# A change to a kernel

A Trainium2 kernel in raw Bass. Each change is traced through the code before it is run; then its result is given, and at the end why.

## The inputs

From the reference program:

~~~python
kernel_name = 'mk_early_fusion_d2_tok_img256_r4_729ce2'
~~~

The reference program's inputs, by name, type and shape:

~~~text
x: float32 [32, 64, 64, 3]
txt: float32 [32, 128, 64]
L0_tok_fc0_w: float32 [3, 32]
L0_tok_fc0_b: float32 [32]
L0_tok_sw0: float32 [32, 32, 20, 20]
L0_tok_cw0: float32 [32, 32]
L0_tok_cb0: float32 [32]
L0_tok_sw1: float32 [32, 32, 20, 20]
L0_tok_cw1: float32 [32, 32]
L0_tok_cb1: float32 [32]
L0_tok_sw2: float32 [32, 32, 20, 20]
L0_tok_cw2: float32 [32, 32]
L0_tok_cb2: float32 [32]
L0_tok_sw3: float32 [32, 32, 20, 20]
L0_tok_cw3: float32 [32, 32]
L0_tok_cb3: float32 [32]
L0_tok_fc1_w: float32 [32, 64]
L0_tok_fc1_b: float32 [64]
L0_tok_fc2_w: float32 [64, 1]
L0_tok_fc2_b: float32 [1]
L0_attn_W_ih: float32 [64, 64]
L0_attn_W_hh: float32 [64, 64]
L0_attn_b_ih: float32 [64]
L0_attn_b_hh: float32 [64]
L0_ffn_gate_w: float32 [64, 8]
L0_ffn_gate_b: float32 [8]
L0_ffn_w1: float32 [8, 64, 256]
L0_ffn_b1: float32 [8, 256]
L0_ffn_w2: float32 [8, 256, 64]
L0_ffn_b2: float32 [8, 64]
L1_attn_Wq: float32 [512, 64]
L1_attn_Wk: float32 [64, 64]
L1_attn_Wv: float32 [64, 64]
L1_attn_Wo: float32 [64, 512]
L1_ffn_Wq_pk: float32 [64, 512]
L1_ffn_pk_keys: float32 [2, 64, 8, 32]
L1_ffn_Wq: float32 [64, 512]
L1_ffn_keys_table: float32 [32768, 64]
L1_ffn_values_table: float32 [32768, 64]
L1_ffn_Wo: float32 [512, 64]
~~~

## The kernel

This version passes the check below. Parts that the changes do not touch are left out, as marked.

~~~python
import numpy as np
import concourse.bass as bass
from concourse import mybir
from contextlib import ExitStack
F32 = mybir.dt.float32
I32 = mybir.dt.int32
U32 = mybir.dt.uint32
ALU = mybir.AluOpType
ACT = mybir.ActivationFunctionType
AX = mybir.AxisListType
B, SIDE, WID, MODES, LAYERS = 32, 64, 32, 20, 4
Q4 = 4
GB = 1
GROUPS = B // (Q4 * GB)
POS = SIDE * SIDE
ROWQ = POS // 512
CHUNKS = MODES // Q4
# ... lines 18 to 20 left out
F_T = ROWQ + CHUNKS
I_T = CHUNKS + ROWQ
T_LAYER = GB * (F_T + I_T)
# ... lines 24 to 26 left out
T_GROUP = LAYERS * T_LAYER + GB * ROWQ
CREDIT = 2
def fourier_constants():
# ... lines 30 to 32 left out
    f1 = np.zeros((2, SIDE, 2, MODES, 2))
    for a in range(2):
        f1[a, :, a, :, 0], f1[a, :, a, :, 1] = cos, -sin
    f2 = np.zeros((SIDE, 2, MODES, 2))
# ... lines 37 to 39 left out
    g3 = np.zeros((MODES, 2, SIDE, 2))
# ... lines 41 to 43 left out
    g4 = np.zeros((2, MODES, 2, 2, SIDE))
# ... lines 45 to 48 left out
SEQ, D = 192, 64
PAIRS = B // 2
TOK = 2 * SEQ
NT3 = TOK // 128
E, FF, CAP = 8, 256, 960
H, TOPK, NK = 8, 16, 64
# ... lines 55 to 60 left out
LOOKUPS = [(h, 4, 0, NC20) for h in (0, 4)] + [(h, 2, 8, NC50) for h in (0, 2, 4, 6)]
# ... lines 62 to 72 left out
def query_pairs():
    at = {}
# ... lines 75 to 82 left out
def number(plan, name, k):
    at = 0
    bank = next(b for n, b, _ in plan if n == name)
    for n, b, c in plan:
        if n == name:
            return bank, at + k
        if b == bank:
            at += c
def total(plan, bank):
    return sum(c for _, b, c in plan if b == bank)
# ... lines 93 to 99 stand in the diff
         "back": [3.5] * 3 + [2.6] * 4 + [2.2] * 3 + [7] * 7 + [4], "keep_x": [2], "rows": [1] * NT3 * H, "ahead": [1] * H, "hold": [1]}
STEPS.update({s + "1": STEPS[s + "0"] for s in ("forward", "mix", "inverse")})
BACK_IN = 3
U1 = 11
def when(section, mark):
    return float(np.interp(mark, range(len(STEPS[section]) + 1), np.cumsum([0] + STEPS[section])))
def weave(engine, chains, begun):
    ends = [sum(when(s, b) - when(s, a) for s, a, b in chain) for chain in chains]
    at = [0.0] * len(chains)
    left = [list(chain) for chain in chains]
    while any(left):
        first = None
# ... lines 112 to 127 left out
def whole(*sections):
    return [(s, 0, len(STEPS[s])) for s in sections]
LAYER_0, LAYER_1 = (tuple(s + str(n) for s in ("forward", "mix", "inverse")) for n in range(2))
def a_round(begin=(), layers=True, end=(), front=True, rows=True, back=True):
    tokenizer = [[*begin, *LAYER_0], ["forward1", "mix1", "inverse1", *end]] if layers else [[], []]
    turned = [("back", 0, BACK_IN)] if back else []
    return ([] if front else [[turned]]) + [
            [turned + whole("rnn", "moe", "att", "pk") if front else [], whole(*tokenizer[0]), whole("hold") + [("rows", 0, U1)] if rows else []],
            [whole("top") if front else [], [("back", BACK_IN, len(STEPS["back"]))] if back else [], whole(*tokenizer[1]),
# ... lines 137 to 143 stand in the diff
    beside = [[whole("rnn", "moe", "att", "pk"), whole(*LAYER_0), [("rows", H, 2 * H)]],
              [whole("top"), whole(*LAYER_1, "tokens"), [("rows", 2 * H, NT3 * H)]],
              [whole("keep_x")]]
    return alone, beside
HALF = POS // 2
def early_fusion(nc, xT, fc0, sw, cwb, fc1, fc2, f1, f2, g3, g4, txt, wrnn, brnn, gw, w1, w2, b2, wq, wk, wv, wot, wpk, keysT, wq5, wo5,
                 table, ident_in, tri_in, iota_in, eight_in, hbase_in, later_in, out):
    tok = nc.dram_tensor("tokens", (B, POS), F32, kind="Internal").ap()
    ctx = ExitStack()
    with ctx:
        sb = lambda n, s, d=F32: ctx.enter_context(nc.sbuf_tensor(n, s, d))
        sem = lambda n: ctx.enter_context(nc.semaphore(n))
        TP = [ctx.enter_context(nc.psum_tensor(f"TP{i}", [128, 512], F32)) for i in range(2)]
        MM = [ctx.enter_context(nc.psum_tensor(f"MM{i}", [128, 512], F32)) for i in range(2)]
        PB = [ctx.enter_context(nc.psum_tensor(f"PB{i}", [128, 512], F32)) for i in range(4)]
        IMG = sb("IMG", [128, GB, POS])
        U = sb("U", [128, SIDE * 2 * MODES])
        COORDS = U[0:Q4 * 3, 0:HALF]
        ROW = U[0:Q4, 0:HALF]
        TURN = sb("TURN", [128, 2, 512])
        FHID = TURN
        SPEC = sb("SPEC", [128, Q4, KWQ])
        SW = sb("SW", [128, 2, HM, SIDE_BY_SIDE * WID])
        CONV = sb("CONV", [128, 129])
        F1, F2, G3, G4 = (sb(n, s) for n, s in (("F1", [128, 80]), ("F2", [128, 40]), ("G3", [40, 128]), ("G4", [80, 128])))
        FW0 = sb("FW0", [Q4 * 3, 128]); FB0 = sb("FB0", [128, 1])
        FW1 = sb("FW1", [128, 2, 128]); FB1 = sb("FB1", [128, 1])
        FW2 = sb("FW2", [128, 2, 4]); FB2 = sb("FB2", [4, 1])
# ... lines 172 to 175 left out
        ID = sb("IDB", [128, 128]); TRI = sb("TRI", [128, 128]); ONES = sb("ONES", [128, 128])
# ... lines 177 to 179 left out
        SEARCH = sb("SEARCH", [128, 1600])
# ... lines 181 to 188 left out
        C50, CI, CR = (SEARCH[:, 400 * n:400 * n + 400].rearrange("p (h c) -> p h c", h=H) for n in range(3))
        FV = sb("FV", [128, H, TOPK]); FP = sb("FP", [128, H, TOPK], U32); PF = sb("PF", [128, H, TOPK]); EQ = SEARCH[:, 800:1600]
        FS = sb("FS", [128, H, TOPK]); S8 = sb("S8", [128, 2, H])
        IDX = sb("IDX", [128, NT3, H, TOPK], I32); WT = sb("WT", [128, NT3, H, TOPK]); XK = sb("XK", [128, NT3, D]); NT2 = sb("NT2", [128, TOK]); NTK = NT2[64:128, :]
        XC = sb("XC", [128, NT3, D]); NTC = NT2[0:64, :]
        GATH = sb("GATH", [128, RING, TOPK, 2 * D]); KV = sb("KV", [128, NT3, 2, H, D])
        Q5 = AREA2[:, :].rearrange("p (c n s q) -> p c n s q", c=H // 2, n=6, s=2); KVT = sb("KVT", [128, H, TOK]); VW = AREA3[:, :].rearrange("p (t h d) -> p t h d", t=NT3, h=H)
        P5 = AREA1[:, 3072:4608].rearrange("p (s h t) -> p s h t", s=2, h=4); NM5 = sb("NM5", [128, 2, 4]); DEN5 = sb("DEN5", [128, 2, 4]); PT = AREA4[:, :].rearrange("p (s n) -> p s n", s=3)
        OUTB = sb("OUTB", [128, NT3, D])
# ... lines 198 to 208 stand in the diff
        passed = {x: sem(f"{x}_passed") for x in ("PE", "DVE", "Pool")}
        block = ctx.enter_context(nc.Block())
        def fence(e):
            e.sem_inc(passed[str(e.engine).split(".")[-1]], 1)
        def event(name, it, k):
            return S[name], (it + 1) * PER[name] + k
# ... lines 215 to 217 left out
        def emptied(kind, it, name, k=0):
            b, n = number(PLANS[kind], name, k)
            return empt[kind, b], (it + 1) * total(PLANS[kind], b) + n + 1
# ... lines 221 to 225 left out
        def credits(e, names, banks=()):
            for n in names: e.sem_inc(S[n], PER[n])
            for k, b in banks:
                e.sem_inc(full[k, b], total(PLANS[k], b)); e.sem_inc(empt[k, b], total(PLANS[k], b))
# ... lines 230 to 243 stand in the diff
                e.dma_start(SW[32 * a:32 * a + 32, n % 2, :, WID * (a % SIDE_BY_SIDE):WID * (a % SIDE_BY_SIDE) + WID],
                            sw[bass.ds((l * CHUNKS + n // 2) * 128 + 32 * a, 32), HM * WID * (n % 2):HM * WID * (n % 2 + 1)].rearrange("i (m o) -> i m o", o=WID)).then_inc(sw_in[n % 2], 16)
        def sp_forward(e, g, l):
            yield 0
            e.wait_ge(mm_full, CREDIT + mm_layer(g, l))
            sp_half(e, l, 0)
            sp_half(e, l, 1)
            e.wait_ge(mm_out, CREDIT + mm_layer(g, l))
# ... lines 252 to 255 left out
        def sp_mix(e, g, l):
            for c in range(1, CHUNKS):
                yield c - 0.8
                e.wait_ge(sw_used, (g * LAYERS + l) * CHUNKS + c)
                sp_half(e, l, 2 * c)
                yield c - 0.4
                e.wait_ge(mm_full, CREDIT + mm_layer(g, l) + GB * F_T + c)
                sp_half(e, l, 2 * c + 1)
        def sp_tokens(e, g):
            for n in range(2 * GB):
# ... lines 266 to 271 stand in the diff
                if n % (ROWQ // 2) == 0:
                    e.wait_ge(coords_in, g * (2 * GB * 16) + 16 * (n // (ROWQ // 2)) + 16)
                c = n % (ROWQ // 2)
                p = mm_slot(e, mm_group(g), n)
                fence(e)
                e.matmul(p[:, :], FW0[:, :], COORDS[:, 512 * c:512 * c + 512], start=True, stop=True).then_inc(mm_full, 1)
        def mm_slot(e, base, n):
            e.wait_ge(mm_out, CREDIT + base + n - 1)
            return MM[n % 2]
        def tp_slot(e, base, n):
            e.wait_ge(tp_out, CREDIT + base + n - 1)
            return TP[n % 2]
        def t_forward(e, g, l, q):
            tb, mb = tp_layer(g, l) + q * F_T, mm_layer(g, l) + q * F_T
            def turn(c):
# ... lines 287 to 289 left out
                m.then_inc(tp_full, 1)
            def along_w(c):
                e.wait_ge(tp_out, CREDIT + tb + c + 1)
# ... lines 293 to 295 left out
                m.then_inc(mm_full, 1)
            yield 0
            if q == 0:
                e.wait_ge(mm_out, CREDIT + mb)
# ... lines 300 to 306 left out
            e.wait_ge(mm_out, CREDIT + mb + ROWQ)
            Uv = U[:, :].rearrange("p (k m) -> p k m", k=MODES)
            def turn2(i):
# ... lines 310 to 312 left out
                m.then_inc(tp_full, 1)
# ... lines 314 to 325 left out
        def t_mix(e, g, l):
            mb = mm_layer(g, l) + GB * F_T
# ... lines 328 to 344 left out
        def t_inverse(e, g, l, q):
            tb = tp_layer(g, l) + GB * F_T + q * I_T
            mb = mm_layer(g, l) + GB * F_T + CHUNKS + q * I_T
# ... lines 348 to 360 left out
            e.wait_ge(mm_out, CREDIT + mb)
# ... lines 362 to 368 left out
            e.wait_ge(mm_out, CREDIT + mb + CHUNKS)
            if q == 0:
                e.wait_ge(conv_in, (g * LAYERS + l) * 128 + 128)
            def turn4(c):
# ... lines 373 to 375 left out
                m.then_inc(tp_full, 1)
            def back_w(c):
                p = mm_slot(e, mb, CHUNKS + c)
                e.matmul(p[:, :], CONV[:, 0:128], IMG[:, q, 512 * c:512 * c + 512], start=True, stop=False, skip_group_check=True)
                e.wait_ge(tp_out, CREDIT + tb + CHUNKS + c + 1)
                for j in range(4):
                    m = e.matmul(p[:, 128 * j:128 * j + 128], TURN[0:80, (CHUNKS + c) % 2, 128 * j:128 * j + 128], G4[:, :], start=False, stop=True, skip_group_check=True)
                m.then_inc(mm_full, 1)
# ... lines 384 to 389 left out
        def t_tokens(e, g):
            mb, tb = mm_last(g), tp_last(g)
            yield 0
            e.wait_ge(mm_out, CREDIT + mb)
            for n in range(GB * ROWQ):
                yield n
                q, c = n // ROWQ, n % ROWQ
                for pr in range(2):
                    p = mm_slot(e, mb, 2 * n + pr)
                    e.matmul(p[:, :], FW1[:, pr, :], IMG[:, q, 512 * c:512 * c + 512], start=True, stop=True).then_inc(mm_full, 1)
                t = tp_slot(e, tb, n)
                yield n + 0.7
                for pr in range(2):
                    e.wait_ge(mm_out, CREDIT + mb + 2 * n + pr + 1)
# ... lines 404 to 409 stand in the diff
        def a_forward(e, g, l, q):
            mb = mm_layer(g, l) + q * F_T
            Uf = U[:, :].rearrange("p (k h r) -> p h k r", k=MODES, r=2)
            for c in range(ROWQ):
# ... lines 414 to 418 left out
        def a_mix(e, g, l):
            mb = mm_layer(g, l) + GB * F_T
# ... lines 421 to 424 left out
        def a_inverse(e, g, l, q):
            mb = mm_layer(g, l) + GB * F_T + CHUNKS + q * I_T
# ... lines 427 to 433 left out
        def a_coords(e, g):
            for n in range(GB * ROWQ):
                yield n + 0.5
                evac(e, mm_group(g), n, IMG[:, n // ROWQ, 512 * (n % ROWQ):512 * (n % ROWQ) + 512], (slice(None), slice(None)), ACT.Identity, bias=FB0[:, :])
        def a_tokens(e, g):
            for n in range(GB * ROWQ):
                yield n + 0.4
# ... lines 441 to 446 stand in the diff
        def swapped(e, base, n, slot, rows):
            e.wait_ge(tp_full, CREDIT + base + n + 1)
            e.tensor_copy(TURN[0:rows, slot, :].rearrange("p (x y c) -> p y x c", x=Q4, y=Q4),
                          TP[n % 2][0:rows, :].rearrange("p (y x c) -> p y x c", x=Q4, y=Q4)).then_inc(tp_out, 1)
        def v_forward(e, g, l, q):
            tb, mb = tp_layer(g, l) + q * F_T, mm_layer(g, l) + q * F_T
            for c in range(ROWQ):
                yield c - 0.3 if c else 0.1
                e.wait_ge(mm_full, CREDIT + mb + c - 1)
                copy(e, tb, c, TURN[:, c % 2, :], 128, 512)
            for i in range(CHUNKS):
                yield ROWQ + i - 0.3 if i else ROWQ + 0.1
                e.wait_ge(mm_full, CREDIT + mb + ROWQ + i - 1)
                swapped(e, tb, ROWQ + i, i % 2, 128)
        def v_inverse(e, g, l, q):
            tb = tp_layer(g, l) + GB * F_T + q * I_T
            mb = mm_layer(g, l) + GB * F_T + CHUNKS + q * I_T
            for i in range(CHUNKS):
                yield i - 0.3 if i else 0.1
                e.wait_ge(mm_full, CREDIT + mb + i - 1)
                swapped(e, tb, i, i % 2, 40)
            for c in range(ROWQ):
                yield CHUNKS + c - 0.3 if c else CHUNKS + 0.1
                e.wait_ge(mm_full, CREDIT + mb + CHUNKS + c - 1)
                copy(e, tb, CHUNKS + c, TURN[0:80, (CHUNKS + c) % 2, :], 80, 512)
        def v_tokens(e, g):
            for n in range(GB * ROWQ):
# ... lines 474 to 499 stand in the diff
                e.dma_start(d, s, **k).then_inc(const_in, 16); n[0] += 1
            e.wait_ge(mask_rows, 2)
            load(WRNN[:, :], wrnn)
            for i in range(2): load(BRNN[64:128, i:i + 1], brnn[i, :].rearrange("(a b) -> a b", b=1))
# ... lines 504 to 513 left out
            for p in range(2):
                for h in range(H):
                    load(KB[32 * (h % 4):32 * (h % 4) + 32, 2 * p + h // 4, 64 * (h % 4):64 * (h % 4) + 64], keysT[(p * H + h) * 32:(p * H + h) * 32 + 32, :])
            assert n[0] == NLOADS, n[0]
        NLOADS = 1 + 2 + 15 + E + 24 + 8 + 16
# ... lines 519 to 525 stand in the diff
                e.dma_start(d, s).then_inc(S["x_in"], 16)
        def sp_back(e, i):
            yield 17.2
            e.wait_ge(*event("out_sb", i, 1))
            e.dma_start(out[bass.ds(i * TOK, TOK), :].rearrange("(t p) d -> p t d", p=128), OUTB[:, :, :]).then_inc(S["stored"], 16)
# ... lines 531 to 537 stand in the diff
                    e.indirect_dma_start(GATH[:, r, k, :], None, table, bass.IndirectOffsetOnAxis(IDX[:, u // H, u % H, k:k + 1], 0)).then_inc(gath[r], 16)
        def bc(ap, n):
            return ap.rearrange("p (t o) -> p t o", o=1).to_broadcast([ap.shape[0], ap.shape[1], n])
        def normalize(e):
            total, var, y, a, half, c = (ST[:, i, :] for i in range(6))
            yield 0
            e.drain()
            e.tensor_reduce(total, X[:, :, :], AX.X, ALU.add); e.drain()
            e.scalar_tensor_tensor(N[:, :, :], bc(total, D), -1.0 / D, X[:, :, :], ALU.mult, ALU.add); e.drain()
            yield 1
            e.tensor_tensor(TMP[:, :, :], N[:, :, :], N[:, :, :], ALU.mult); e.drain()
            e.tensor_reduce(var, TMP[:, :, :], AX.X, ALU.add); e.drain()
            e.tensor_scalar(var, var, 1.0 / D, EPS, ALU.mult, ALU.add); e.drain()
            yield 2
            e.tensor_scalar(a.bitcast(I32), var.bitcast(I32), 1, None, ALU.logical_shift_right)
            e.tensor_scalar(half, var, -0.5, None, ALU.mult); e.drain()
            e.tensor_scalar(y.bitcast(I32), a.bitcast(I32), -1.0, float(0x5F3759DF), ALU.mult, ALU.add); e.drain()
            for k in range(4):
                if k == 1: yield 3
                e.tensor_tensor(c, y, y, ALU.mult); e.drain()
                e.tensor_tensor(c, c, half, ALU.mult); e.drain()
                e.scalar_tensor_tensor(y, c, 1.5, y, ALU.add, ALU.mult); e.drain()
            e.tensor_tensor(N[:, :, :], N[:, :, :], bc(y, D), ALU.mult).then_inc(S["normed"], 1)
        def v_rnn(e, j):
            yield 0
            e.wait_ge(*event("x_in", j, 80))
            fence(e)
            yield from normalize(e)
            yield 7.6
            e.wait_ge(*filled("front", j, "rnn_back"))
            e.tensor_tensor(X[:, :, :], X[:, :, :], PB[2][:, 0:192].rearrange("p (t d) -> p t d", d=D), ALU.add).then_inc(empt["front", 2], 1)
        def v_moe(e, j):
# ... lines 570 to 575 left out
            e.tensor_tensor(LG[:, :, :], L, bc(m, E), ALU.subtract).then_inc(empt["front", 1], 1)
            e.wait_ge(*emptied("front", j, "gate"))
            fence(e)
            e.drain().then_inc(S["shifted"], 1)
# ... lines 580 to 591 left out
            e.tensor_copy(NTR[96:96 + E, :], PB[0][0:E, 0:TOK]).then_inc(empt["front", 0], 1)
            yield 6.5
            e.wait_ge(*filled("front", j, "place"))
            e.tensor_tensor(LG[:, :, :], PB[1][:, 0:24].rearrange("p (t e) -> p t e", e=E), OH[:, :, :], ALU.mult).then_inc(empt["front", 1], 1)
# ... lines 596 to 605 left out
            e.tensor_tensor(Y[:, :, :], PB[1][:, 0:192].rearrange("p (t d) -> p t d", d=D), bc(sc, D), ALU.mult).then_inc(empt["front", 1], 1); e.drain()
# ... lines 607 to 614 left out
        def v_att(e, j):
# ... lines 616 to 626 left out
            def finish(b):
                e.wait_ge(*emptied("front", j, "scoreB", 3 * b + 2)); e.wait_ge(*emptied("front", j, "scoreA", 3 * b + 2))
                e.reciprocal(DEN[:, 12 * b:12 * b + 12], DEN[:, 12 * b:12 * b + 12]); e.drain()
                e.tensor_tensor(WON[:, :, :].rearrange("p (a c) d -> p a c d", a=3),
                                WOT[:, :, :].rearrange("p (a c) d -> p a c d", a=3),
                                DEN[:, 12 * b:12 * b + 12].rearrange("p (a c o) -> p a c o", a=3, o=1).to_broadcast([128, 3, 4, D]),
                                ALU.mult).then_inc(S["rden"], 1)
# ... lines 634 to 636 left out
                e.tensor_copy(Z2[:, :], PB[0][0:64, SEQ:2 * SEQ]).then_inc(empt["front", 0], 1)
            for n in range(12):
# ... lines 639 to 641 left out
                e.tensor_reduce(NM[:, 2 * n:2 * n + 2], PB[bank("front", name)][:, 0:384].rearrange("p (a t) -> p a t", t=SEQ), AX.X, ALU.max, negate=True).then_inc(S["maxed"], 2)
# ... lines 643 to 650 left out
            e.wait_ge(*filled("front", j, "att"))
            e.tensor_tensor(X[:, :, :], X[:, :, :], PB[2][:, 0:192].rearrange("p (t d) -> p t d", d=D), ALU.add).then_inc(empt["front", 2], 1)
# ... lines 653 to 657 left out
                e.tensor_copy(QPK[:, 2 * n + 1, :], PB[3][:, 0:TOK]).then_inc(empt["front", 3], 1)
# ... lines 659 to 661 left out
                e.tensor_copy(SIM[:, t, 1, :], PB[3][:, :]).then_inc(empt["front", 3], 1)
        def v_top(e, j):
            def weights(t):
                e.wait_ge(*event("exp_top", j, t + 1))
                e.tensor_reduce(S8[:, 0, :], FS[:, :, :], AX.X, ALU.add); e.drain()
# ... lines 667 to 729 stand in the diff
        def a_consume(e, i, u):
            yield u
            r = u % RING
            e.wait_ge(gath[r], (i * (NT3 * H // RING) + u // RING + 1) * 16 * TOPK)
            e.wait_ge(*event("kept_wt", i, u // H + 1))
# ... lines 735 to 737 left out
            m.then_inc(S["multiplied"], 1)
        def v_consume(e, i, u):
            yield u + 0.6
            e.wait_ge(*event("multiplied", i, u + 1))
            e.tensor_reduce(KV[:, u // H, :, u % H, :], GATH[:, u % RING, :, :].rearrange("p k (c d) -> p c d k", c=2), AX.X, ALU.add).then_inc(S["gather_free"], 1)
        def v_keep_x(e, j, back, front):
# ... lines 744 to 749 left out
            if front:
                e.wait_ge(*emptied("front", j, "pkT"))
                e.tensor_copy(XK[:, :, :], X[:, :, :])
                e.tensor_copy(NTK[:, :], NT4[:, :])
                e.drain().then_inc(S["kept_x"], 1)
        def v_back(e, i):
            yield 0
            e.drain().then_inc(S["weighted"], 1)
# ... lines 758 to 792 left out
            e.tensor_tensor(OUTB[p, t, :], XC[p, t, :], PB[1][p, 64 * t:64 * t + 64], ALU.add).then_inc(empt["back", 1], 1)
# ... lines 794 to 798 left out
        def kvt_out(e, n):
            t, hh = n // 2, n % 2
            dst = KVT[:, 4 * hh:4 * hh + 4, 128 * t:128 * t + 128]
            src = PB[2 + n % 2][:, :].rearrange("p (h n) -> p h n", n=128)
            return e.tensor_copy(dst, src) if n % 2 else e.activation(dst, src, ACT.Copy)
        def a_rnn(e, j):
            yield 4.4
            e.wait_ge(*filled("front", j, "xT"))
            e.activation(RS[0:64, :, :].rearrange("p a b -> p (a b)"), PB[0][0:64, 0:TOK], ACT.Copy).then_inc(empt["front", 0], 1)
            for s in range(2):
                yield 5.5 + s
                e.wait_ge(*filled("front", j, "rnn", s))
                e.activation(RS[64:128, 1 - s, :], PB[1][64:128, 0:SEQ], ACT.Tanh, bias=BSUM[64:128, :]).then_inc(empt["front", 1], 1)
        def a_moe(e, j):
            yield 4.3
            e.wait_ge(*filled("front", j, "moeT"))
            e.activation(NTR[0:64, :], PB[0][0:64, 0:TOK], ACT.Copy).then_inc(empt["front", 0], 1)
            yield 5
            e.wait_ge(*event("shifted", j, 1))
            e.activation(LE[:, :, :], LG[:, :, :], ACT.Exp).then_inc(S["exped"], 1)
            for n in range(16):
                name = ("hidA", "hidB")[n % 2]
                if n % 2 == 0: yield 6.5 + n // 2
                e.wait_ge(*filled("front", j, name, n // 2))
                e.activation(HID[:, n % 4, :], PB[2 + n % 2][:, 0:TOK], ACT.Relu).then_inc(empt["front", 2 + n % 2], 1)
            yield 7.1 + E
            e.wait_ge(*filled("front", j, "expert"))
            e.activation(YT[:, :], PB[0][0:64, 0:TOK], ACT.Copy).then_inc(empt["front", 0], 1)
        def a_att(e, j):
            yield 4.4
            e.wait_ge(*filled("front", j, "attT"))
            e.activation(NTR[0:64, :], PB[0][0:64, 0:TOK], ACT.Copy).then_inc(empt["front", 0], 1)
            for n in range(5):
                yield 5.5 + n
                e.wait_ge(*filled("front", j, "qkvA", n))
                if n < 4:
                    for dst, src in q_slots(2 * n, PB[2]):
                        ins = e.activation(dst, src, ACT.Copy, scale=float(1 / np.sqrt(np.float32(8))))
                else:
                    ins = e.activation(KT[:, :].rearrange("p (b c o) -> p b c o", b=2, c=3), PB[2][0:64, 0:TOK].rearrange("p (b o c) -> p b c o", b=2, c=3), ACT.Copy)
                ins.then_inc(empt["front", 2], 1)
            for n in range(12):
                yield 10.6 + n // 2
                name = ("scoreA", "scoreB")[n % 2]
                e.wait_ge(*event("maxed", j, 2 * n + 2))
                for a in range(2):
                    ins = e.activation(P[:, 2 * n + a, :], PB[2 + n % 2][:, SEQ * a:SEQ * a + SEQ], ACT.Exp, bias=NM[:, 2 * n + a:2 * n + a + 1], accum_out=DEN[:, 2 * n + a:2 * n + a + 1])
                ins.then_inc(empt["front", 2 + n % 2], 1)
# ... lines 847 to 913 left out
        def q_slots(h, bank):
            src = bank[0:64, 0:TOK].rearrange("p (b s r) -> p b r s", b=2, r=3)
# ... lines 916 to 924 left out
        def t_rnn(e, j):
            yield 4
            if not (isinstance(j, int) and j < 2):
                e.wait_ge(*event("out_sb", j - 3, 1))
                e.wait_ge(*emptied("back", j - 2, "kvA", 2)); e.wait_ge(*emptied("back", j - 2, "kvB", 2))
            t_turn(e, j, "xT", 1)
            yield 4.7
            e.wait_ge(*emptied("front", j, "xT"))
            for s in range(2):
                yield 5 + s
                e.wait_ge(*free("front", j, "rnn", s))
                fence(e)
                e.matmul(PB[1][64:128, 0:SEQ], WRNN[:, :], RS[:, s, :], start=True, stop=True).then_inc(full["front", 1], 1)
            yield 7
            e.wait_ge(*emptied("front", j, "rnn", 1))
            e.wait_ge(*free("front", j, "rnn_back"))
            fence(e)
            i64 = ID[64:128, 64:128]
            e.transpose(PB[2][:, 0:64], RS[64:128, 1, 0:128], i64)
            e.transpose(PB[2][0:64, 64:128], RS[64:128, 1, 128:192], i64)
            e.matmul(PB[2][64:128, 64:128], RS[64:128, 0, 0:64], i64, start=True, stop=True)
            e.transpose(PB[2][:, 128:192], RS[64:128, 0, 64:192], i64).then_inc(full["front", 2], 1)
        def t_moe(e, j):
# ... lines 948 to 1000 left out
        def t_att(e, j):
# ... lines 1002 to 1079 left out
        def t_back(e, i):
# ... lines 1081 to 1117 left out
            def turnp(nb):
                e.wait_ge(*event("scaled5", i, nb + 1))
# ... lines 1120 to 1127 left out
            def outs(nb):
                e.wait_ge(*emptied("back", i, "pt0", nb))
                if nb == 0: e.wait_ge(*emptied("back", i, "vwA", 2))
# ... lines 1131 to 1138 left out
            e.wait_ge(*emptied("back", i, "q5A", 1)); e.wait_ge(*emptied("back", i, "q5B", 1))
            yield 10
            sims(0); sims(1)
            for nb in range(6):
                yield 11 + nb
                if nb < 5: sims(2 * nb + 2); sims(2 * nb + 3)
                yield 11.6 + nb
# ... lines 1146 to 1161 stand in the diff
            run(beside, 0, 1, 2)
            with e.Fori(1, GROUPS - 1) as g:
                run(a_round(begin=("coords",)), 2 * g - 1, g + 1, 0)
                run(a_round(end=("tokens",)), 2 * g, g + 1, 2)
            with e.Fori(2 * GROUPS - 3, PAIRS - 1) as i:
                run(a_round(layers=False), i, GROUPS, None)
            run(a_round(layers=False, front=False), PAIRS - 1, None, None)
            run([[whole("back")]], PAIRS, None, None)
        def units(consume, e, i, lo, hi):
            def steps():
                for u in range(lo, hi): yield from consume(e, i, u)
            return steps
        def first_unit(i):
# ... lines 1175 to 1202 stand in the diff
            def before(e):
                for t in (FW0, FW1, FW2, CONV, KB, ONES, RS, OHS, AREA4, SW, WO5):
                    e.memset(t[:], 1.0 if t is ONES else 0.0).then_inc(zeroed, 1)
            before(e)
# ... lines 1207 to 1209 left out
        def _(e):
            def before(e):
                credits(e, ["normed", "shifted", "one_hot", "maxed", "rden", "shift_top", "kept_idx", "kept_wt", "kept_x", "gather_free", "weighted", "maxed5", "scaled5", "out_sb"],
                        [(k, b) for k in PLANS for b in range(4)])
# ... lines 1214 to 1244 stand in the diff
        g["x"].transpose(0, 3, 1, 2).reshape(B * 3, POS),
        np.concatenate([g["L0_tok_fc0_w"], g["L0_tok_fc0_b"][None]], 0),
        np.stack([g[f"L0_tok_sw{n}"] for n in range(LAYERS)]).reshape(LAYERS, WID, WID, MODES, Q4, CHUNKS)
          .transpose(0, 5, 4, 1, 3, 2).reshape(LAYERS * CHUNKS * 128, MODES * WID),
        np.concatenate([np.concatenate([g[f"L0_tok_cw{n}"].T, g[f"L0_tok_cb{n}"][:, None]], 1) for n in range(LAYERS)], 0),
# ... lines 1250 to 1294 left out
~~~

## The check

Each version is built for the chip and then run in the instruction-level simulator with its race detector on. The run must end, and the outputs must be finite and agree with the reference within bounds. A version can fail by a data race, a semaphore race, a deadlock, NaN or inf, wrong values, a read of memory that it has not written, or a refusal by the build. The simulator fills memory that was never written with NaN and refuses most reads of bytes that still belong to an earlier tile.

## Change 1, to the kernel above

~~~diff
--- before.py
+++ after.py
@@ -93,7 +93,7 @@
 PLANS = {"front": FRONT, "back": BACK}
 TOP_STEPS = 11
 STEPS = {"coords": [2.2] * (GB * ROWQ), "forward0": [1.7] * F_T, "mix0": [5.3] * CHUNKS, "inverse0": [2.8] * CHUNKS + [2.2] * ROWQ,
-         "tokens": [3.5] * (GB * ROWQ),
+         "tokens": [3.5] * (GB * ROWQ), "tokens_a": [2] * ROWQ, "tokens_b": [2] * ROWQ,
          "rnn": [4, 3, 2.5, 2.5, 1.2, 1.2, 1.2, 1.2], "moe": [2, 2.5, 2.5, 2.5, 3, 3, 3] + [4.6] * E + [6],
          "att": [2, 2.5, 2.5, 2.5, 1.5] + [3] * 5 + [3.3] * 6 + [5, 5], "pk": [2, 2.5, 2.5, 2.5, 1.5, 2.5, 2.5, 2.7, 2.7, 2.7],
          "top": [3, 3, 3, 3, 4, 4, 4, 4, 4, 4, 2] * NT3,
@@ -137,7 +137,7 @@
              [("rows", U1, NT3 * H)] if rows else []],
             [whole("keep_x")]]
 def first_rounds():
-    alone = [[whole("rnn", "moe", "att", "pk")],
+    alone = [[whole("rnn", "moe", "att", "pk"), whole("tokens_b")],
              [[("top", 0, TOP_STEPS)], whole("coords") + [("forward0", 0, ROWQ)]],
              [[("top", TOP_STEPS, len(STEPS["top"]))], [("forward0", ROWQ, F_T)] + whole(*LAYER_0[1:], *LAYER_1), whole("hold", "ahead")],
              [whole("keep_x")]]
@@ -198,11 +198,11 @@
         full = {(k, b): sem(f"{k}_full{b}") for k in PLANS for b in range(4)}
         empt = {(k, b): sem(f"{k}_out{b}") for k in PLANS for b in range(4)}
         PER = {"x_in": 80, "normed": 4, "shifted": 1, "exped": 1, "one_hot": 1, "h_kept": 1, "maxed": 24, "masked": 12,
-               "rden": 2, "shift_top": NT3, "exp_top": NT3, "kept_idx": NT3, "kept_wt": NT3, "kept_x": 1,
+               "rden": 2, "shift_top": NT3, "exp_top": NT3, "kept_idx": 2 * NT3, "kept_wt": NT3, "kept_x": 1,
                "gather_free": NT3 * H, "weighted": 1, "maxed5": 12, "scaled5": 6, "out_sb": 1, "stored": 16, "multiplied": NT3 * H}
         S = {n: sem(n) for n in PER}
         gath = [sem(f"gathered{r}") for r in range(RING)]
-        tokenizer_in, const_in, zeroed = sem("tokenizer_weights_in"), sem("mixer_weights_in"), sem("buffers_zeroed"); mask_rows = sem("mask_rows_set")
+        first_in = sem("first_weights_in"); tokenizer_in, const_in, zeroed = sem("tokenizer_weights_in"), sem("mixer_weights_in"), sem("buffers_zeroed"); mask_rows = sem("mask_rows_set")
         sw_used = sem("sw_first_half_used"); coords_in = sem("coords_in"); sw_in = [sem("sw_in0"), sem("sw_in1")]; conv_in = sem("conv_in")
         tp_full = sem("turned"); tp_out = sem("turned_out"); mm_full = sem("multiplied_full"); mm_out = sem("multiplied_out")
         row_out = sem("tokens_stored")
@@ -230,14 +230,16 @@
         tokv = tok.rearrange("b (h w) -> (b h) w", w=D)
         def mm_group(g): return M_GROUP * g
         def mm_layer(g, l): return M_GROUP * g + M_IN + M_LAYER * l
-        def tp_layer(g, l): return T_GROUP * g + T_LAYER * l
+        def tp_group(g): return 0 if isinstance(g, int) and g == 0 else T_GROUP * g + ROWQ
+        def tp_layer(g, l): return tp_group(g) + T_LAYER * l
         def mm_last(g): return M_GROUP * g + M_IN + LAYERS * M_LAYER
-        def tp_last(g): return T_GROUP * g + LAYERS * T_LAYER
+        def tp_last(g): return tp_group(g) + LAYERS * T_LAYER
+        def rows_stored(g): return 16 if isinstance(g, int) and g == 0 else 16 * (2 * g + 2) + 16
         def sp_coords(e, g):
             for n in range(2 * GB):
                 yield ROWQ // 2 * n
                 if n: e.wait_ge(mm_full, CREDIT + mm_group(g) + ROWQ // 2 * n)
-                else: e.wait_ge(row_out, 16 * 2 * GB * g + 16)
+                else: e.wait_ge(row_out, rows_stored(g))
                 e.dma_start(COORDS, xT[bass.ds((g * GB + n // 2) * (Q4 * 3), Q4 * 3), HALF * (n % 2):HALF * (n % 2) + HALF]).then_inc(coords_in, 16)
         def sp_half(e, l, n):
             for a in range(Q4):
@@ -266,6 +268,11 @@
                 yield ROWQ // 2 * (n + 1) - 0.05
                 e.wait_ge(tp_out, CREDIT + tp_last(g) + ROWQ // 2 * (n + 1))
                 e.dma_start(tok[bass.ds((g * GB + n // 2) * Q4, Q4), HALF * (n % 2):HALF * (n % 2) + HALF], ROW).then_inc(row_out, 16)
+        def sp_half_tokens(e, pr):
+            for n in range(2):
+                yield ROWQ // 2 * (n + 1) - 0.05
+                e.wait_ge(tp_out, CREDIT + tp_last(0) + ROWQ * pr + ROWQ // 2 * (n + 1))
+                e.dma_start(tok[2 * pr:2 * pr + 2, HALF * n:HALF * n + HALF], ROW[0:2, :]).then_inc(row_out, 16)
         def t_coords(e, g):
             for n in range(GB * ROWQ):
                 yield n
@@ -404,6 +411,22 @@
                     fence(e)
                     m = e.matmul(t[0:4, :], FW2[:, pr, :], FHID[:, pr, :], start=(pr == 0), stop=(pr == 1))
                 m.then_inc(tp_full, 1)
+        def t_half_tokens(e, pr):
+            mb, tb, n0 = mm_last(0), tp_last(0), ROWQ * pr
+            def first(c):
+                p = mm_slot(e, mb, n0 + c)
+                e.matmul(p[:, :], FW1[:, pr, :], IMG[:, 0, 512 * c:512 * c + 512], start=True, stop=True).then_inc(mm_full, 1)
+            yield 0
+            e.wait_ge(mm_out, CREDIT + mb + n0)
+            first(0)
+            for c in range(ROWQ):
+                yield c
+                if c + 1 < ROWQ: first(c + 1)
+                yield c + 0.7
+                t = tp_slot(e, tb, n0 + c)
+                e.wait_ge(mm_out, CREDIT + mb + n0 + c + 1)
+                fence(e)
+                e.matmul(t[0:2, :], FW2[:, pr, 2 * pr:2 * pr + 2], FHID[:, c % 2, :], start=True, stop=True).then_inc(tp_full, 1)
         def evac(e, base, n, dst, src, func=ACT.Copy, **kw):
             e.wait_ge(mm_full, CREDIT + base + n + 1)
             e.activation(dst, MM[n % 2][src] if not callable(src) else src(MM[n % 2]), func, **kw).then_inc(mm_out, 1)
@@ -441,6 +464,11 @@
                 for pr in range(2):
                     e.wait_ge(tp_full, CREDIT + tp_last(g) + n)
                     evac(e, mm_last(g), 2 * n + pr, FHID[:, pr, :], (slice(None), slice(None)), ACT.Gelu, bias=FB1[:, :])
+        def a_half_tokens(e, pr):
+            for c in range(ROWQ):
+                yield c + 0.4
+                e.wait_ge(tp_full, CREDIT + tp_last(0) + ROWQ * pr + c - 1)
+                evac(e, mm_last(0), ROWQ * pr + c, FHID[:, c % 2, :], (slice(None), slice(None)), ACT.Gelu, bias=FB1[:, :])
         def copy(e, base, n, dst, rows, cols):
             e.wait_ge(tp_full, CREDIT + base + n + 1)
             e.tensor_copy(dst, TP[n % 2][0:rows, 0:cols]).then_inc(tp_out, 1)
@@ -474,26 +502,38 @@
                 yield n + 0.9
                 e.wait_ge(tp_full, CREDIT + tp_last(g) + n + 1)
                 if n % (ROWQ // 2) == 0:
-                    e.wait_ge(row_out, 16 * (2 * GB * g + n // (ROWQ // 2)) + 16)
+                    e.wait_ge(row_out, rows_stored(g) + 16 * (n // (ROWQ // 2)))
                 c = n % (ROWQ // 2)
                 e.tensor_scalar(ROW[:, 512 * c:512 * c + 512], TP[n % 2][0:4, :], FB2[:, :], None, ALU.add).then_inc(tp_out, 1)
+        def v_half_tokens(e, pr):
+            for c in range(ROWQ):
+                yield c + 0.9
+                n = ROWQ * pr + c
+                e.wait_ge(tp_full, CREDIT + tp_last(0) + n + 1)
+                if c % (ROWQ // 2) == 0:
+                    e.wait_ge(row_out, 16 * (n // (ROWQ // 2)) + 16)
+                k = c % (ROWQ // 2)
+                e.tensor_scalar(ROW[0:2, 512 * k:512 * k + 512], TP[n % 2][0:2, :], FB2[0:2, :], None, ALU.add).then_inc(tp_out, 1)
         def sp_setup(e):
             credits(e, ["x_in", "stored"])
             e.sem_inc(row_out, 16)
-            e.wait_ge(zeroed, 11)
+            e.wait_ge(zeroed, 1)
+            for a in range(Q4):
+                e.dma_start(FW0[3 * a:3 * a + 3, 32 * a:32 * a + 32], fc0[0:3, :]).then_inc(first_in, 16)
+                e.dma_start(FB0[32 * a:32 * a + 32, :], fc0[3, :].rearrange("(a b) -> a b", b=1)).then_inc(first_in, 16)
+        def a_setup(e):
+            e.wait_ge(zeroed, 3)
             def load(d, s, **k):
                 e.dma_start(d, s, **k).then_inc(tokenizer_in, 16)
+            for d, s in ((ID, ident_in), (F1, f1), (F2, f2), (G3, g3), (G4, g4)):
+                load(d[:, :], s)
             for a in range(Q4):
-                load(FW0[3 * a:3 * a + 3, 32 * a:32 * a + 32], fc0[0:3, :])
-                load(FB0[32 * a:32 * a + 32, :], fc0[3, :].rearrange("(a b) -> a b", b=1))
                 load(FW1[32 * a:32 * a + 32, a // 2, 64 * (a % 2):64 * (a % 2) + 64], fc1[0:WID, :])
                 load(FW2[64 * (a % 2):64 * (a % 2) + 64, a // 2, a:a + 1], fc2[0:64, :])
                 load(FB2[a:a + 1, :], fc2[64:65, :])
             for a in range(2):
                 load(FB1[64 * a:64 * a + 64, :], fc1[WID, :].rearrange("(a b) -> a b", b=1))
-            for d, s in ((F1, f1), (F2, f2), (G3, g3), (G4, g4), (ID, ident_in)):
-                load(d[:, :], s)
-        N_TOKENIZER = 5 * Q4 + 2 + 5
+        N_TOKENIZER = 3 * Q4 + 2 + 5
         def sp_mixers(e):
             n = [0]
             def load(d, s, **k):
@@ -519,7 +559,7 @@
         def sp_front(e, j, g):
             yield 0
             e.wait_ge(*event("kept_x", j - 1, 1))
-            e.wait_ge(row_out, 16 * 2 * GB * g + 16)
+            e.wait_ge(row_out, 48 if isinstance(j, int) and j == 0 else rows_stored(g))
             for d, s in ((X[0:64, 0, :], tokv[bass.ds(j * 128, 64), :]), (X[64:128, 0, :], txt[bass.ds(j * 256, 64), :]),
                          (X[0:64, 1, :], txt[bass.ds(j * 256 + 64, 64), :]), (X[64:128, 1, :], tokv[bass.ds(j * 128 + 64, 64), :]),
                          (X[:, 2, :], txt[bass.ds(j * 256 + 128, 128), :])):
@@ -531,7 +571,7 @@
         def pool_gather(e, i):
             for u in range(NT3 * H):
                 r = u % RING
-                if u % H == 0: e.wait_ge(*event("kept_idx", i, u // H + 1))
+                if u % 4 == 0: e.wait_ge(*event("kept_idx", i, u // 4 + 1))
                 e.wait_ge(*event("gather_free", i, u + 1 - RING))
                 fence(e)
                 for k in range(TOPK):
@@ -667,63 +707,75 @@
                 e.reciprocal(S8[:, 1, :], S8[:, 0, :]); e.drain()
                 e.tensor_tensor(WT[:, t, :, :], FS[:, :, :], S8[:, 1, :].rearrange("p (h o) -> p h o", o=1).to_broadcast([128, H, TOPK]), ALU.mult)
                 e.drain().then_inc(S["kept_wt"], 1)
-            for t in range(NT3):
-                yield TOP_STEPS * t
-                e.wait_ge(*emptied("front", j, "simA", t))
-                fence(e)
-                lists = [(p, h) for p in range(2) for h in range(H)]
+            def search(t, h0, h1, at0, f):
+                heads = slice(h0, h1)
+                nh8 = h1 - h0
+                lists = [(p, h) for p in range(2) for h in range(h0, h1)]
                 e.drain()
                 for p, h in lists: e.max(V16[:, p, h, 0:8], SIM[:, t, p, 64 * h:64 * h + 64])
                 e.drain()
                 for p, h in lists:
-                    if h == 0: yield TOP_STEPS * t + 1 + p
+                    if h == h0: yield at0 + f * (1 + p)
                     e.match_replace(SIMR[:, p, 64 * h:64 * h + 64], V16[:, p, h, 0:8], SIM[:, t, p, 64 * h:64 * h + 64], -FMAX)
                     e.max_index(I16[:, p, h, 0:8], V16[:, p, h, 0:8], SIM[:, t, p, 64 * h:64 * h + 64])
-                yield TOP_STEPS * t + 3
+                yield at0 + f * 3
                 if t: weights(t - 1)
                 e.drain()
                 for p, h in lists: e.max(V16[:, p, h, 8:16], SIMR[:, p, 64 * h:64 * h + 64])
                 e.drain()
                 for p, h in lists: e.max_index(I16[:, p, h, 8:16], V16[:, p, h, 8:16], SIMR[:, p, 64 * h:64 * h + 64])
                 e.drain()
-                yield TOP_STEPS * t + 4
-                e.tensor_copy(IF[:, :, :, :].rearrange("p a h k -> p (a h k)"), I16[:, :, :, :].rearrange("p a h k -> p (a h k)")); e.drain()
-                e.tensor_scalar(IF[:, 1, :, :], IF[:, 1, :, :], float(NK), None, ALU.mult); e.drain()
-                e.tensor_tensor(IF[:, 1, :, :], IF[:, 1, :, :], HBASE[:, :].rearrange("p (h o) -> p h o", o=1).to_broadcast([128, H, TOPK]), ALU.add); e.drain()
+                yield at0 + f * 4
+                for p in range(2):
+                    e.tensor_copy(IF[:, p, heads, :], I16[:, p, heads, :])
+                e.drain()
+                e.tensor_scalar(IF[:, 1, heads, :], IF[:, 1, heads, :], float(NK), None, ALU.mult); e.drain()
+                e.tensor_tensor(IF[:, 1, heads, :], IF[:, 1, heads, :], HBASE[:, heads].rearrange("p (h o) -> p h o", o=1).to_broadcast([128, nh8, TOPK]), ALU.add); e.drain()
                 for src, dst in ((V16, C50), (IF, CI)):
                     at = 0
                     for r0, n, r1, m in CANDIDATES:
-                        e.tensor_tensor(dst[:, :, at:at + n * m], src[:, 0, :, r0:r0 + n].to_broadcast([128, H, m]) if n == 1 else src[:, 0, :, r0:r0 + n],
-                                        src[:, 1, :, r1:r1 + m].to_broadcast([128, H, n]) if m == 1 and n > 1 else src[:, 1, :, r1:r1 + m], ALU.add)
+                        e.tensor_tensor(dst[:, heads, at:at + n * m], src[:, 0, heads, r0:r0 + n].to_broadcast([128, nh8, m]) if n == 1 else src[:, 0, heads, r0:r0 + n],
+                                        src[:, 1, heads, r1:r1 + m].to_broadcast([128, nh8, n]) if m == 1 and n > 1 else src[:, 1, heads, r1:r1 + m], ALU.add)
                         at += n * m
-                yield TOP_STEPS * t + 5
+                yield at0 + f * 5
                 e.drain()
-                for h in range(H): e.max(FV[:, h, 0:8], C50[:, h, :])
+                for h in range(h0, h1): e.max(FV[:, h, 0:8], C50[:, h, :])
                 e.drain()
-                for h in range(H):
+                for h in range(h0, h1):
                     e.match_replace(CR[:, h, :], FV[:, h, 0:8], C50[:, h, :], -FMAX)
                     e.max_index(FP[:, h, 0:8], FV[:, h, 0:8], C50[:, h, :])
                 e.drain()
-                for h in range(H): e.max(FV[:, h, 8:16], CR[:, h, :])
+                for h in range(h0, h1): e.max(FV[:, h, 8:16], CR[:, h, :])
                 e.drain()
-                for h in range(H): e.max_index(FP[:, h, 8:16], FV[:, h, 8:16], CR[:, h, :])
-                e.tensor_tensor(FS[:, :, :], FV[:, :, :], FV[:, :, 0:1].to_broadcast([128, H, TOPK]), ALU.subtract); e.drain().then_inc(S["shift_top"], 1)
-                yield TOP_STEPS * t + 5.5
-                e.tensor_copy(PF[:, :, :], FP[:, :, :]); e.drain()
-                for g, (h0, nh, k0, nc) in enumerate(LOOKUPS):
-                    yield TOP_STEPS * t + 6 + g * 4 / len(LOOKUPS)
+                for h in range(h0, h1): e.max_index(FP[:, h, 8:16], FV[:, h, 8:16], CR[:, h, :])
+                e.tensor_tensor(FS[:, heads, :], FV[:, heads, :], FV[:, heads, 0:1].to_broadcast([128, nh8, TOPK]), ALU.subtract); e.drain()
+                if h1 == H: e.drain().then_inc(S["shift_top"], 1)
+                yield at0 + f * 5.5
+                e.tensor_copy(PF[:, heads, :], FP[:, heads, :]); e.drain()
+                lookups = [k for k in LOOKUPS if h0 <= k[0] < h1]
+                for g, (q0, nh, k0, nc) in enumerate(lookups):
+                    yield at0 + f * (6 + g * 4 / len(lookups))
                     hit = EQ[:, 0:nh * 8 * nc].rearrange("p (h k c) -> p h k c", h=nh, k=8)
-                    place = PF[:, h0:h0 + nh, k0:k0 + 8]
+                    place = PF[:, q0:q0 + nh, k0:k0 + 8]
                     e.tensor_tensor(hit, IOTA[:, 0:nc].rearrange("p (a b c) -> p a b c", a=1, b=1).to_broadcast([128, nh, 8, nc]),
                                     place.rearrange("p h (k o) -> p h k o", o=1).to_broadcast([128, nh, 8, nc]), ALU.is_equal)
                     e.drain()
-                    e.tensor_tensor(hit, hit, CI[:, h0:h0 + nh, 0:nc].rearrange("p h (o c) -> p h o c", o=1).to_broadcast([128, nh, 8, nc]), ALU.mult)
-                    yield TOP_STEPS * t + 6 + (g + 0.6) * 4 / len(LOOKUPS)
+                    e.tensor_tensor(hit, hit, CI[:, q0:q0 + nh, 0:nc].rearrange("p h (o c) -> p h o c", o=1).to_broadcast([128, nh, 8, nc]), ALU.mult)
+                    yield at0 + f * (6 + (g + 0.6) * 4 / len(lookups))
                     e.drain()
                     e.tensor_reduce(place, hit, AX.X, ALU.add); e.drain()
-                yield TOP_STEPS * t + 10
-                e.tensor_copy(IDX[:, t, :, :], PF[:, :, :])
-                e.drain().then_inc(S["kept_idx"], 1)
+                yield at0 + f * 10
+                e.tensor_copy(IDX[:, t, heads, :], PF[:, heads, :])
+                e.drain().then_inc(S["kept_idx"], 1 if nh8 < H else 2)
+            for t in range(NT3):
+                yield TOP_STEPS * t
+                e.wait_ge(*emptied("front", j, "simA", t))
+                fence(e)
+                if t == 0 and isinstance(j, int) and j == 0:
+                    yield from search(t, 0, H // 2, TOP_STEPS * t, 0.5)
+                    yield from search(t, H // 2, H, TOP_STEPS * (t + 0.5), 0.5)
+                else:
+                    yield from search(t, 0, H, TOP_STEPS * t, 1)
                 if t == NT3 - 1:
                     yield TOP_STEPS * NT3 - 0.1
                     weights(t)
@@ -1146,16 +1198,17 @@
                 turnp(nb)
                 yield 11.9 + nb
                 outs(nb)
-        def rounds(e, sections, mixers, loads=lambda e: None):
+        def rounds(e, sections, mixers, loads=lambda e: None, constants=lambda e: None):
             def run(windows, i, g, l):
                 engine, begun = sections(e, i - 1, i, i + 1, g, l), {}
                 for chains in windows:
                     weave(engine, chains, begun)
             run([[whole("coords")]], 0, 0, None)
-            loads(e)
+            constants(e)
             with e.Fori(0, LAYERS // 2) as l:
                 run([[whole(*LAYER_0, *LAYER_1)]], 0, 0, 2 * l)
-            run([[whole("tokens")]], 0, 0, None)
+            loads(e)
+            run([[whole("tokens_a")]], 0, 0, None)
             mixers(e)
             alone, beside = first_rounds()
             run(alone, -1, 1, 0)
@@ -1175,28 +1228,28 @@
             return H if isinstance(i, int) and i == 0 else 0
         def QUEUE(e, k, i, j, g, l):
             return {"coords": lambda: sp_coords(e, g), "forward0": lambda: sp_forward(e, g, l), "forward1": lambda: sp_forward(e, g, l + 1), "mix0": lambda: sp_mix(e, g, l), "mix1": lambda: sp_mix(e, g, l + 1),
-                    "tokens": lambda: sp_tokens(e, g), "rnn": lambda: sp_front(e, j, g), "back": lambda: sp_back(e, k)}
+                    "tokens": lambda: sp_tokens(e, g), "tokens_a": lambda: sp_half_tokens(e, 0), "tokens_b": lambda: sp_half_tokens(e, 1), "rnn": lambda: sp_front(e, j, g), "back": lambda: sp_back(e, k)}
         def TENSOR(e, k, i, j, g, l):
             return {"coords": lambda: t_coords(e, g), "forward0": lambda: t_forward(e, g, l, 0), "forward1": lambda: t_forward(e, g, l + 1, 0),
                     "mix0": lambda: t_mix(e, g, l), "mix1": lambda: t_mix(e, g, l + 1), "inverse0": lambda: t_inverse(e, g, l, 0), "inverse1": lambda: t_inverse(e, g, l + 1, 0),
-                    "tokens": lambda: t_tokens(e, g), "rnn": lambda: t_rnn(e, j), "moe": lambda: t_moe(e, j), "att": lambda: t_att(e, j),
+                    "tokens": lambda: t_tokens(e, g), "tokens_a": lambda: t_half_tokens(e, 0), "tokens_b": lambda: t_half_tokens(e, 1), "rnn": lambda: t_rnn(e, j), "moe": lambda: t_moe(e, j), "att": lambda: t_att(e, j),
                     "pk": lambda: t_pk(e, j), "back": lambda: t_back(e, k)}
         def SCALAR(e, k, i, j, g, l):
             return {"coords": lambda: a_coords(e, g), "forward0": lambda: a_forward(e, g, l, 0), "forward1": lambda: a_forward(e, g, l + 1, 0),
                     "mix0": lambda: a_mix(e, g, l), "mix1": lambda: a_mix(e, g, l + 1), "inverse0": lambda: a_inverse(e, g, l, 0), "inverse1": lambda: a_inverse(e, g, l + 1, 0),
-                    "tokens": lambda: a_tokens(e, g), "rnn": lambda: a_rnn(e, j), "moe": lambda: a_moe(e, j), "att": lambda: a_att(e, j),
+                    "tokens": lambda: a_tokens(e, g), "tokens_a": lambda: a_half_tokens(e, 0), "tokens_b": lambda: a_half_tokens(e, 1), "rnn": lambda: a_rnn(e, j), "moe": lambda: a_moe(e, j), "att": lambda: a_att(e, j),
                     "pk": lambda: a_pk(e, j), "top": lambda: a_top(e, j), "back": lambda: a_back(e, k),
                     "rows": units(a_consume, e, i, first_unit(i), NT3 * H), "ahead": units(a_consume, e, j, 0, H)}
         def VECTOR(e, k, i, j, g, l):
             return {"forward0": lambda: v_forward(e, g, l, 0), "forward1": lambda: v_forward(e, g, l + 1, 0),
                     "inverse0": lambda: v_inverse(e, g, l, 0), "inverse1": lambda: v_inverse(e, g, l + 1, 0),
-                    "tokens": lambda: v_tokens(e, g), "rnn": lambda: v_rnn(e, j), "moe": lambda: v_moe(e, j), "att": lambda: v_att(e, j),
+                    "tokens": lambda: v_tokens(e, g), "tokens_a": lambda: v_half_tokens(e, 0), "tokens_b": lambda: v_half_tokens(e, 1), "rnn": lambda: v_rnn(e, j), "moe": lambda: v_moe(e, j), "att": lambda: v_att(e, j),
                     "pk": lambda: v_pk(e, j), "top": lambda: v_top(e, j), "back": lambda: v_back(e, k), "keep_x": lambda: v_keep_x(e, j, not isinstance(i, int) or i >= 0, not isinstance(i, int) or i < PAIRS - 1),
                     "rows": units(v_consume, e, i, first_unit(i), NT3 * H), "ahead": units(v_consume, e, j, 0, H)}
         @block.sync
         def _(e):
             sp_setup(e)
-            rounds(e, QUEUE, lambda e: None, sp_mixers)
+            rounds(e, QUEUE, lambda e: None, sp_mixers, lambda e: e.wait_ge(zeroed, 11))
             e.wait_ge(*event("stored", PAIRS - 1, 16))
         @block.gpsimd
         def _(e):
@@ -1214,31 +1267,37 @@
                 e.sem_inc(tp_out, CREDIT); e.sem_inc(tp_full, CREDIT)
                 e.memset(W1[64:96, :], 0.0).then_inc(mask_rows, 1); e.memset(W1[96:96 + E, :], -1e38).then_inc(mask_rows, 1)
                 e.memset(NTR[64:96, :], 0.0); e.drain(); e.memset(NTR[64:65, :], 1.0); e.memset(NEG[:, :], -FMAX); e.memset(PICK[:, :], 0.0); e.drain(); e.memset(PICK[0:64, 0:1], D ** -0.5); e.memset(PICK[64:128, 1:2], D ** -0.5); e.memset(BIG[:, 0:1], 1e4); e.memset(BIG[:, 1:2], -1e4)
+            def constants(e):
                 e.wait_ge(tokenizer_in, 16 * N_TOKENIZER)
             def mixers(e):
                 e.wait_ge(const_in, 16 * NLOADS)
                 e.tensor_tensor(BSUM[64:128, :], BRNN[64:128, 0:1], BRNN[64:128, 1:2], ALU.add)
                 e.drain().then_inc(zeroed, 1)
             before(e)
-            rounds(e, VECTOR, mixers)
+            rounds(e, VECTOR, mixers, constants=constants)
         @block.scalar
         def _(e):
             def before(e):
                 credits(e, ["exped", "exp_top", "multiplied"])
                 e.sem_inc(mm_out, CREDIT); e.sem_inc(mm_full, CREDIT)
+                a_setup(e)
+                e.wait_ge(first_in, 16 * 2 * Q4)
+            def constants(e):
                 e.wait_ge(tokenizer_in, 16 * N_TOKENIZER); e.wait_ge(zeroed, 11)
             def mixers(e):
                 e.wait_ge(const_in, 16 * NLOADS); e.wait_ge(zeroed, 12)
             before(e)
-            rounds(e, SCALAR, mixers)
+            rounds(e, SCALAR, mixers, constants=constants)
         @block.tensor
         def _(e):
             def before(e):
+                e.wait_ge(first_in, 16 * 2 * Q4)
+            def constants(e):
                 e.wait_ge(tokenizer_in, 16 * N_TOKENIZER); e.wait_ge(zeroed, 11)
             def mixers(e):
                 e.wait_ge(const_in, 16 * NLOADS); e.wait_ge(zeroed, 12)
             before(e)
-            rounds(e, TENSOR, mixers)
+            rounds(e, TENSOR, mixers, constants=constants)
 def layouts(inputs):
     g = {n: np.asarray(a) for n, a in inputs.items()}
     return [
~~~

### Trace

1. Hunks in order.
 - `STEPS` gains `tokens_a` and `tokens_b`, and `first_rounds` runs `tokens_b` beside `rnn…pk`.
 - `kept_idx` goes from `NT3` to `2 * NT3`, and semaphore `first_in` is new.
 - `tp_group`, `tp_layer`, `tp_last`, `rows_stored` and the `sp_coords` wait change.
 - New `sp/t/a/v_half_tokens` touch MM, TP, FHID (TURN), ROW (U), `tok` and `row_out`.
 - `sp_setup` is split: FW0 and FB0 on SP, the rest in `a_setup` on ScalarE; `N_TOKENIZER` changes.
 - The `sp_front` wait on `row_out` and the `pool_gather` wait on `kept_idx` change.
 - `v_top` becomes `search`, called by half the heads for `j == 0`, `t == 0`.
 - `rounds` gets `constants`, and `loads` moves behind the layer loop. Engine tables and `before` functions change.

2. Setup. Pool zeroes FW0, FW1, FW2, CONV, …, one `zeroed` increment each. `e.wait_ge(zeroed, 1)` covers FW0, and `wait_ge(zeroed, 3)` covers FW1 and FW2. Could increment 1 arrive before FW0 is complete on every core? The Trainium skill's GPSIMD page says an instruction completes when all eight cores are done, and each core takes its shares in order, so the count holds. FB0, FB1 and FB2 are written whole by their DMAs: 4×32, 2×64 and 4×1 rows.

3. Counts. `first_in` gets 2·4 DMAs = 128, and ScalarE and TensorE wait `16 * 2 * Q4` = 128. `a_setup` loads 5 + 12 + 2 = 19, and `N_TOKENIZER = 3 * Q4 + 2 + 5` = 19. Coords needs only FW0, FB0 and COORDS. Everything else is behind `constants`, where TensorE and ScalarE wait for `tokenizer_in` and `zeroed` 11, VectorE for `tokenizer_in` and SP for `zeroed` 11. SP's wait precedes the first SW load. ScalarE issues `mm_out`/`mm_full` credits before `a_setup`, so no cycle arises. VectorE has no `coords` section.

4. Late mixer loads. `sp_mixers` now follows the layer loop, and `mixers(e)` on the users still waits for `const_in`. SP's 11-wait already covers KB and WO5. VectorE's increment of `zeroed` to 12 follows `const_in`, so it cannot meet an earlier threshold.

5. Transpose count. With `GB = 1`, `F_T` = 8+5 = 13, `T_LAYER` = 26 and `T_GROUP` = 104+8 = 112. Group 0 now makes 104 + 16 = 120 turns. `tp_group(1)` = 112 + 8 = 120, and each later group adds 112. MM still sees 16 token products in group 0.

6. `row_out` starts at 16. The `tokens_a` DMAs bring 32 and 48, `tokens_b` 64 and 80. `rows_stored(1)` = 16·4+16 = 80. At g = 8 it is 16·18+16 = 304, and 16 + 64 + 7·32 = 304. `sp_front(0)` waits for 48, when `tok[0:2]` is stored, which is `tokv` rows 0..127. Could a `tokens_b` DMA help meet 48? `v_half_tokens` at n = 8 itself waits `16 * 2 + 16` = 48 before writing ROW, and SP waits for that `tp_out`; closed. At n = 4 and 12 the waits are 32 and 64, so ROW is not overwritten under a store.

7. Half-token slots. pr = 0 first waits for every earlier `mm_out`, so the last TP[0] turn is also evacuated: its product followed its copy. c = 0: `first(0)` in MM[0], `first(1)` in MM[1], then the second product after evacuation 0. c = 1: `first(2)` needs `mm_out` count 1. c = 7 issues no further first product. At pr = 1, n = 8 uses TP[0], and `tp_out` base+7 covers index 6. ScalarE overwrites FHID[c%2] after `tp_full` base+c−1, which covers the product of c−2; for pr = 1 the base shifts by 8. All reuse is closed.

8. Values. `FW2[:, pr, 2*pr:2*pr+2]` holds images 2pr and 2pr+1, matching `FW1[:, pr, :]`. Output is [2, 512], lhsT [128, 2]. FB2's four rows are identical, so `FB2[0:2]` suits both halves. The store writes `tok[2*pr:2*pr+2]`. Shapes and operands are legal.

9. Does `tokens_b` collide with `coords` of group 1? Coords is in the next window. Its COORDS write waits for 80, and the IMG overwrite follows a later TensorE product; the Trainium skill says matmuls finish in program order. Inside its window the marks are consistent: `first(c)` at c−1, Gelu c+0.4, second product c+0.7, VectorE c+0.9, SP 3.95 and 7.95.

10. Split search. Heads 0..3 run at marks 0 to 5, heads 4..7 at 5.5 to 10.5, inside 11. LOOKUPS filtered give (0,4),(0,2),(2,2) and (4,4),(4,2),(6,2). EQ covers SEARCH 800:1600 and CR covers 800:1200. Does the second half's CR write hit live EQ? The last `tensor_reduce(place, …)` is drained first, and C50/CI slices are per head; closed. IF, FP, PF and FS are sliced with a drain between producer and reader.

11. `kept_idx`: first half +1, second +1, other tiles +2, so 6 per pair. Pool waits u//4+1 = 1..6. Value 1 at u = 0 means IDX heads 0..3 are written; u = 4 waits for 2; u = 20 waits for 6. Credits use PER = 6.

12. `shift_top` for j = 0, t = 0 now comes only when `h1 == H`, near mark 8 rather than 5. Does ScalarE's `a_top` sit in its queue ahead of coords evacuations that VectorE's `v_forward` needs before mark 8? That could form a ScalarE–VectorE cycle. The marks of `a_top` and the weave's choice rule are left out, so it cannot be decided. `weights(0)` consumes `exp_top` only in the next tile, which allows a late Exp.

13. Weighing. Counts, slots, values and buffers close. The remaining doubt is step 12, a deadlock resting on unseen lines. The riskiest new access is the ROW rewrite in `tokens_b`, closed by `e.wait_ge(row_out, 16 * (n // (ROWQ // 2)) + 16)`. The forecast is a pass, with deadlock the main alternative.

Verdict before the run: it passes the check (chance of passing: 66 in 100).

### Result

The version passed the check. It also gave the right result on a Trainium2 chip.

## Why change 1 passed

A near version failed with a data race:

~~~text
RaceCondition: Single-core race (core 0)
WRITE(SW) without proper synchronization with prior op WRITE(SW) which is Pool instruction #14, but this WRITE is only synchronized with Pool instructions through #7. The current op is SDMA packets on HWDGE queue of SP (qSPDynamicHW) engines 0,1,2,3,4,5,6,7,8,9,10,11,12,13,14,15 (#29 on engine 0).
Prior Instruction I-1563 :  PL Memset out=[dt.float32@SW_set:[[2560, 128], [1, 2560]]] mode=Const constant=0  update:S[buffers_zeroed]++1
[cut]
~~~

From that version to this one:

~~~diff
--- before.py
+++ after.py
@@ -522,5 +522,5 @@
                 e.dma_start(FW0[3 * a:3 * a + 3, 32 * a:32 * a + 32], fc0[0:3, :]).then_inc(first_in, 16)
                 e.dma_start(FB0[32 * a:32 * a + 32, :], fc0[3, :].rearrange("(a b) -> a b", b=1)).then_inc(first_in, 16)
-        def sp_constants(e):
+        def a_setup(e):
             e.wait_ge(zeroed, 3)
             def load(d, s, **k):
@@ -1250,5 +1250,5 @@
         def _(e):
             sp_setup(e)
-            rounds(e, QUEUE, lambda e: None, sp_mixers, sp_constants)
+            rounds(e, QUEUE, lambda e: None, sp_mixers, lambda e: e.wait_ge(zeroed, 11))
             e.wait_ge(*event("stored", PAIRS - 1, 16))
         @block.gpsimd
@@ -1281,4 +1281,5 @@
                 credits(e, ["exped", "exp_top", "multiplied"])
                 e.sem_inc(mm_out, CREDIT); e.sem_inc(mm_full, CREDIT)
+                a_setup(e)
                 e.wait_ge(first_in, 16 * 2 * Q4)
             def constants(e):
~~~

The easiest place to break is the first spectral-weight load on SP. `sp_setup` now waits only `e.wait_ge(zeroed, 1)`, while Pool's memsets take FW0, FW1, FW2, CONV, KB, ONES, RS, OHS, AREA4, SW, WO5 in that order, so SW is the tenth increment. `sp_half` writes SW by DMA without a `zeroed` wait of its own. The guard is `lambda e: e.wait_ge(zeroed, 11)`, passed as SP's `constants`. `rounds` calls it after `coords` and before the layer loop, hence before any SW load.

The near version passed `sp_constants` there, whose only wait was `e.wait_ge(zeroed, 3)`. Its message fits: the prior write is the memset of `SW_set`, Pool #14, and SP's DMA is synchronized only through #7. Third to tenth increment is seven memsets, as is #7 to #14. The message names SW for both writes, and in the printed code SP's DMAs into SW are those of `sp_half`. The rule, two writes that no wait orders, comes from the message.

In this version the loads stand in `a_setup` on ScalarE. There a wait of 3 suffices, since the only zeroed buffers it loads are FW1 and FW2, and ScalarE waits for 11 later. What the near version does on a chip is not run; the passing version gave the right result there.

The trace in hindsight. The forecast was right. Step 3 decided it: it put SP behind `zeroed` 11 and noted that "SP's wait precedes the first SW load", the order that the near version lacked. Recounted: 19 tokenizer loads, 128 on `first_in`, 120 turns in group 0, `row_out` 80 and 304, 6 on `kept_idx` per pair. Step 13 named the ROW rewrite as riskiest; the near run shows SW was the place that broke. Step 12 rested on left-out lines, the marks of `a_top` and the choice rule of `weave`; the pass settles that the later `shift_top` causes no deadlock in the simulated run, and the chip run also ended.

To carry over. When start-up waits are lowered or setup loads move between queues, check each later DMA on the old queue into a zeroed buffer: count which memset increment covers that buffer and find a wait for it on the issuing queue.
